# A change to a kernel

A Trainium2 kernel in Tile. Each change is traced through the code before it is run; then its result is given, and at the end why.

## The inputs

From the reference program:

~~~python
kernel_name = 'mk_conv_seq_d2_conv_nchw256_6d8f5b'
~~~

The reference program's inputs, by name, type and shape:

~~~text
x: float32 [4, 256, 64, 64]
L0_conv_wq: float32 [32, 256]
L0_conv_bq: float32 [32]
L0_conv_wk: float32 [32, 256]
L0_conv_bk: float32 [32]
L0_conv_wv: float32 [256, 256]
L0_conv_bv: float32 [256]
L0_conv_gamma: float32 [1]
L1_conv_gn1_w: float32 [256]
L1_conv_gn1_b: float32 [256]
L1_conv_f_w: float32 [96, 256]
L1_conv_f_b: float32 [96]
L1_conv_v_w: float32 [96, 256]
L1_conv_v_b: float32 [96]
L1_conv_proj_w: float32 [256, 96]
L1_conv_proj_b: float32 [256]
L1_conv_sim_alpha: float32 []
L1_conv_sim_beta: float32 []
L1_conv_ls1: float32 [256]
L1_conv_gn2_w: float32 [256]
L1_conv_gn2_b: float32 [256]
L1_conv_mlp_w1: float32 [1024, 256]
L1_conv_mlp_b1: float32 [1024]
L1_conv_mlp_w2: float32 [256, 1024]
L1_conv_mlp_b2: float32 [256]
L1_conv_ls2: float32 [256]
L1_conv_dw_w: float32 [256]
L1_conv_dw_g: float32 [256]
L1_conv_dw_b: float32 [256]
L1_conv_dw_m: float32 [256]
L1_conv_dw_v: float32 [256]
L1_conv_pw_w: float32 [256, 256]
L1_conv_pw_g: float32 [256]
L1_conv_pw_b: float32 [256]
L1_conv_pw_m: float32 [256]
L1_conv_pw_v: float32 [256]
~~~

## The kernel

This version passes the check below. Parts that the changes do not touch are left out, as marked.

~~~python
from contextlib import ExitStack
import concourse.bass as bass
import concourse.tile as tile
from concourse import mybir
from concourse.masks import make_identity
from concourse._compat import with_exitstack
F32 = mybir.dt.float32
AF = mybir.ActivationFunctionType
ALU = mybir.AluOpType
AX = mybir.AxisListType
P = 128
B, C, H, W = 4, 256, 64, 64
N = H * W
KC = C // P
NB = 512
NBLK = N // NB
XT = 1024
D = 32
HEADS, HD = 4, 24
ED = HEADS * HD
HID = 4 * C
GN_EPS = 1e-5
BN_EPS = 1e-3
L2_EPS = 1e-12
RG, GRP = 4, N // NB
LEAD, SLOTS = 9, 10
PC = [
# ... lines 28 to 30 left out
PV = {"b1": 0, "f_b": 8, "bq": 9, "bk": 10, "alpha": 11, "beta": 12, "gamma": 13}
NPV = 14
K_H4, K_H64, K_BD, K_POOL = 0, 4, 68, 164
NK = 676
# ... lines 35 to 52 left out
):
    nc = tc.nc
    PSUM = bass.MemoryType.PSUM
    const = ctx.enter_context(tc.tile_pool(name="const", bufs=1))
    big = ctx.enter_context(tc.tile_pool(name="big", bufs=1))
    spool = ctx.enter_context(tc.tile_pool(name="spool", bufs=N // XT + SLOTS))
    work = ctx.enter_context(tc.tile_pool(name="work", bufs=2))
    small = ctx.enter_context(tc.tile_pool(name="small", bufs=2))
    ps_s = ctx.enter_context(tc.tile_pool(name="ps_s", bufs=2, space=PSUM))
    ps_a = ctx.enter_context(tc.tile_pool(name="ps_a", bufs=1, space=PSUM))
    ps_m = ctx.enter_context(tc.tile_pool(name="ps_m", bufs=2, space=PSUM))
    def load_x(b, t):
        xb = x[b].rearrange("(k p) h w -> p k (h w)", p=P)
        xt = spool.tile([P, KC, XT], F32, tag="s", name=f"x_{b}_{t}")
        for k in range(KC):
            nc.sync.dma_start(out=xt[:, k, :], in_=xb[:, k, t * XT : (t + 1) * XT])
        return xt
    def loaded(name, ap, shape):
        t = const.tile(shape, F32, name=name)
        nc.sync.dma_start(out=t, in_=ap)
        return t
    wqk_s = const.tile([P, KC, 2, D], F32, name="wqk_s")
# ... lines 75 to 77 left out
    bqk_s = const.tile([P, 2], F32, name="bqk_s")
# ... lines 79 to 84 left out
    gbv = const.tile([P, KC], F32, name="gbv")
# ... lines 86 to 89 left out
    pool_w = const.tile([P, 8, 32], F32, name="pool_w")
# ... lines 91 to 94 left out
    wfv_l = spool.tile([P, KC, 2 * ED], F32, tag="s", name="wfv_l")
    nc.sync.dma_start(out=wfv_l, in_=wfv.rearrange("(k p) m -> p k m", p=P))
    mix = const.tile([P, KC, 2, 2 * ED + 32], F32, name="mix")
    for f in range(2):
        nc.gpsimd.tensor_copy(mix[:, :, f, 16 : 16 + 2 * ED], wfv_l)
    fvb = const.tile([P, 2 * ED], F32, name="fvb")
    nc.sync.dma_start(out=fvb[:, ED:], in_=v_b.partition_broadcast(P))
    wproj_s = const.tile([ED + 1, C], F32, name="wproj_s")
# ... lines 103 to 105 left out
    w1_s = loaded("w1_s", w1.rearrange("(k p) m -> p k m", p=P), [P, KC, HID])
    w2_s = loaded("w2_s", w2.rearrange("(k p) m -> p k m", p=P), [P, HID // P, C])
    wpw_s = loaded("wpw_s", wpw.rearrange("(k p) m -> p k m", p=P), [P, KC, C])
    ident = const.tile([P, P], F32, name="ident")
    make_identity(nc, ident)
    ones = const.tile([P, P], F32, name="ones")
    nc.gpsimd.memset(ones, 1.0)
    avg = const.tile([P, P], F32, name="avg")
    nc.gpsimd.memset(avg, 1.0 / P)
    left = const.tile([P, P], F32, name="left")
    nc.vector.tensor_tensor(left, ident, avg, ALU.subtract)
    rank = const.tile([P, 4], F32, name="rank")
    for m in range(4):
        nc.gpsimd.memset(rank[:, m : m + 1], 4.0 - m)
    def par(name, k=None):
        i = PC.index(name)
        return pc_s[:, :, i] if k is None else pc_s[:, k, i : i + 1]
    def pvc(name, p=P, off=0):
        i = PV[name] + off
        return pv_s[:p, i : i + 1]
    def rsqrt(dst, src, eps, meanwhile=lambda: None):
        nc.vector.tensor_scalar(dst, src, eps, None, ALU.add)
        nc.scalar.activation(dst, dst, AF.Sqrt)
        meanwhile()
        nc.vector.reciprocal(dst, dst)
    dw_d = const.tile([P, KC], F32, name="dw_d")
    dw_e = const.tile([P, KC], F32, name="dw_e")
    pw_s = const.tile([P, KC], F32, name="pw_s")
    pw_e = const.tile([P, KC], F32, name="pw_e")
    lsb1 = const.tile([P, KC], F32, name="lsb1")
    ab = const.tile([P, 2], F32, name="ab")
    fb_w = const.tile([ED, P], F32, name="fb_w")
    wf_t = const.tile([ED, C], F32, name="wf_t")
    W_A, W_CD = w1_s[:, 0, : HID // 2], w1_s[:, 0, HID // 2 :]
    W_B, W_D = w1_s[:, 1, : HID // 2], w1_s[:, 1, HID // 2 :]
    def derived():
        for s, e, g, v, m, b_ in (
            (dw_d, dw_e, "dw_g", "dw_v", "dw_m", "dw_b"),
            (pw_s, pw_e, "pw_g", "pw_v", "pw_m", "pw_b"),
        ):
            rsqrt(s, par(v), BN_EPS)
            nc.vector.tensor_tensor(s, s, par(g), ALU.mult)
            nc.vector.tensor_tensor(e, s, par(m), ALU.mult)
            nc.vector.tensor_tensor(e, par(b_), e, ALU.subtract)
        nc.vector.tensor_tensor(dw_d, dw_d, par("dw_w"), ALU.mult)
        nc.vector.tensor_tensor(lsb1, par("ls2"), par("mlp_b2"), ALU.mult)
        nc.vector.tensor_tensor(lsb1, lsb1, dw_d, ALU.mult)
        nc.vector.tensor_tensor(dw_e, dw_e, lsb1, ALU.add)
        nc.gpsimd.tensor_tensor(W_CD, W_CD, W_D, ALU.add)
        nc.gpsimd.tensor_scalar(W_D, W_D, -1.0, None, ALU.mult)
        nc.vector.tensor_scalar(gbv, gbv, pvc("gamma"), None, ALU.mult)
        nc.vector.tensor_scalar(ab, pv_s[:, PV["alpha"] : PV["alpha"] + 2], 0.5, None, ALU.mult)
        tps = ps_m.tile([P, NB], F32, tag="m", name="wf_p")
        for k in range(KC):
            nc.tensor.transpose(
                tps[:ED, k * P : (k + 1) * P], mix[:, k, 0, 16 : 16 + ED], ident
            )
        nc.tensor.matmul(tps[:, C : C + ED], fb_w, ident[:ED, :ED], start=True, stop=True)
        nc.vector.tensor_copy(wf_t, tps[:ED, :C])
        nc.vector.tensor_copy(fvb[:, :ED], tps[:, C : C + ED])
    probe = const.tile([P, 1], F32, name="probe")
    nc.gpsimd.memset(probe, 1.0)
    def table(f):
        nc.scalar.activation(probe, probe, f)
    def group_norm(b, which, stats, fill, meanwhile=lambda: None):
        nm = f"{which}_{b}"
        mv = small.tile([P, 2], F32, tag="mv", name=f"mv_{nm}")
        nc.vector.bn_aggr(mv, stats.rearrange("p i s -> p (i s)"))
        ps1 = ps_a.tile([P, NB], F32, tag="a0", name=f"gnm_{nm}")
        nc.tensor.matmul(ps1[:, 0:1], left, mv[:, 0:1], start=True, stop=True)
        nc.tensor.matmul(ps1[:, 1:2], avg, mv[:, 0:1], start=True, stop=True)
        fill(1)
        dv = small.tile([P, 2], F32, tag="dv", name=f"dv_{nm}")
        nc.vector.tensor_copy(dv, ps1[:, 0:2])
        nc.vector.scalar_tensor_tensor(
            mv[:, 1:2], dv[:, 0:1], dv[:, 0:1], mv[:, 1:2], ALU.mult, ALU.add
        )
        nc.vector.tensor_scalar(dv[:, 1:2], dv[:, 1:2], -1.0, None, ALU.mult)
        ps2 = ps_a.tile([P, NB], F32, tag="a1", name=f"gnv_{nm}")
        nc.tensor.matmul(ps2[:, 0:1], avg, mv[:, 1:2], start=True, stop=True)
        rstd = small.tile([P, 1], F32, tag="rstd", name=f"rstd_{nm}")
        rsqrt(rstd, ps2[:, 0:1], GN_EPS, meanwhile)
        fill(3 if which == "gn1" else 1)
        if which == "gn2":
            table(AF.Gelu_apprx_tanh)
        ga = small.tile([P, KC], F32, tag="ga", name=f"ga_{nm}")
        gb = small.tile([P, KC], F32, tag="gb", name=f"gb_{nm}")
        nc.vector.tensor_scalar(ga, par(f"{which}_w"), rstd, None, ALU.mult)
        nc.vector.scalar_tensor_tensor(gb, ga, dv[:, 1:2], par(f"{which}_b"), ALU.mult, ALU.add)
        return ga, gb
    def block(tiles, k, nb):
        o = (nb % 2) * NB
        return tiles[nb // 2][:, k, o : o + NB]
    class Parts:
        pass
    def attention(b, xs):
        own = {}
        stats = small.tile([P, 2 * NBLK, 6], F32, tag="stats", name=f"st1_{b}")
        cells = small.tile([P, KC, NBLK, 4], F32, tag="cells", name=f"cells_{b}")
        qs, slots, mxs, accs, tops, rdens, ts = {}, {}, {}, {}, {}, {}, {}
        def k_half(i):
            if i == 0:
                own["k"] = big.tile([P, GRP, P], F32, tag="k", name=f"k_{b}")
            ps = ps_m.tile([P, 2, 2, P], F32, tag="m", name=f"kp_{b}_{i}")
            for t in range(2):
                for k in range(KC):
                    for r in range(RG):
                        nc.tensor.matmul(
                            ps[r * D : (r + 1) * D, t],
                            wqk_s[:, k, 1],
                            xs[2 * i + t][:, k].rearrange("p (g r n) -> p r g n", g=2, r=RG)[:, r],
                            start=(k == 0),
                            stop=(k == KC - 1),
                        )
            nc.scalar.activation(
                own["k"][:, 4 * i : 4 * i + 4, :].rearrange("p (t g) n -> p t g n", t=2),
                ps,
                AF.Identity,
                bias=bqk_s[:, 1:2],
            )
        vps = {}
        def v_half(i):
            if i == 0:
                own["v"] = big.tile([P, N // P, C], F32, tag="v", name=f"v_{b}")
            if i % 2 == 0:
                vps[0] = ps_m.tile([P, 2, C], F32, tag="m", name=f"vp_{b}_{i // 2}")
# ... lines 232 to 242 left out
        def v_pair(i):
            v_half(2 * i)
            v_half(2 * i + 1)
        def q_four(i):
            ps = ps_m.tile([P, NB], F32, tag="m", name=f"qp_{b}_{i}")
            for k in range(KC):
                for r in range(RG):
                    nc.tensor.matmul(
                        ps[r * D : (r + 1) * D],
                        wqk_s[:, k, 0],
                        block(xs, k, 4 * i + r),
                        start=(k == 0),
                        stop=(k == KC - 1),
                    )
            own["q"] = work.tile([P, NB], F32, tag="q4", bufs=1, name=f"q4_{b}_{i}")
            nc.scalar.activation(own["q"], ps, AF.Identity, bias=bqk_s[:, 0:1])
        def q_block(nb, dma=nc.scalar):
            qs[nb] = work.tile([P, NB], F32, tag="q", name=f"q_{b}_{nb}")
            r = nb % 4
            for g in range(RG):
                dma.dma_start(
                    out=qs[nb][g * D : (g + 1) * D], in_=own["q"][r * D : (r + 1) * D]
                )
        def score(u, hooks=None, later=None):
            nb, g = divmod(u, GRP)
            q_s, k_s = qs[nb], own["k"]
            s = slots[u] = spool.tile([P, RG, NB], F32, tag="s", name=f"s_{b}_{u}")
            halves = [
                ps_s.tile([P, 2, NB], F32, tag="s", name=f"sc_{b}_{u}_{h}") for h in range(2)
            ]
            for r in range(RG):
                rows = slice(r * D, (r + 1) * D)
                nc.tensor.matmul(
                    halves[r // 2][:, r % 2, :], k_s[rows, g, :], q_s[rows, :], start=True, stop=True
                )
            if g == 0:
                tops[nb] = work.tile([P, 2, NB], F32, tag="top", bufs=1, name=f"top_{b}_{nb}")
            top = tops[nb]
            if hooks is not None:
                nc.scalar.copy(s[:, 0:2, :], halves[0])
                hooks.append(lambda: nc.scalar.copy(s[:, 2:4, :], halves[1]))
                for h in range(1 if g == 0 else 0, 2):
                    for i in range(2):
                        later.append(
                            lambda h=h, i=i: nc.vector.tensor_tensor(
                                top[:, i], s[:, i] if g == 0 else top[:, i], s[:, 2 * h + i], ALU.max
                            )
                        )
                return
            nc.scalar.copy(s[:, 0:2, :], halves[0])
            if g == 0:
                nc.vector.tensor_tensor(top, halves[1], s[:, 0:2, :], ALU.max)
            else:
                nc.vector.tensor_tensor(top, halves[1], top, ALU.max)
            nc.scalar.copy(s[:, 2:4, :], halves[1])
            if g:
                nc.vector.tensor_tensor(top, halves[0], top, ALU.max)
        def fold(nb):
            top = tops[nb]
            nc.vector.tensor_tensor(top[:, 0], top[:, 0], top[:, 1], ALU.max)
        def across(nb, tag="w", bufs=3):
            top = tops.pop(nb)
            tp = ps_m.tile([P, 4, P], F32, tag="m", name=f"tt_{b}_{nb}")
            for j in range(4):
                nc.tensor.transpose(tp[:, j, :], top[:, 0, j * P : (j + 1) * P], ident)
            mx = small.tile([P, 4], F32, tag="mx", name=f"mx_{b}_{nb}")
            nc.vector.tensor_reduce(mx, tp, AX.X, ALU.max)
            dg = work.tile([P, 4, P], F32, tag=tag, bufs=bufs, name=f"dg_{b}_{nb}")
            nc.vector.tensor_tensor(
                dg,
                ident.unsqueeze(1).to_broadcast([P, 4, P]),
                mx.unsqueeze(2).to_broadcast([P, 4, P]),
                ALU.mult,
            )
            return dg
        def spread(nb, dg):
            mxs[nb] = ps_m.tile([P, NB], F32, tag="m", name=f"mb_{b}_{nb}")
            nc.tensor.matmul(
                mxs[nb], ones, dg.rearrange("p j n -> p (j n)"), start=True, stop=True
            )
        def exps(u):
            nb, g = divmod(u, GRP)
            s = slots[u]
            if g == 0:
                accs[nb] = work.tile([P, 2, NB], F32, tag="acc", bufs=1, name=f"acc_{b}_{nb}")
            acc = accs[nb]
            for h in range(2):
                sh = s[:, 2 * h : 2 * h + 2, :]
                nc.vector.tensor_tensor(
                    sh, sh, mxs[nb].unsqueeze(1).to_broadcast([P, 2, NB]), ALU.subtract
                )
                nc.scalar.activation(sh, sh, AF.Exp)
            if g == 0:
                nc.gpsimd.tensor_tensor(acc, s[:, 0:2], s[:, 2:4], ALU.add)
            else:
                for h in range(2):
                    nc.gpsimd.tensor_tensor(acc, acc, s[:, 2 * h : 2 * h + 2], ALU.add)
        def weigh(u, av, quarter):
            g = u % GRP
            for c in range(KC):
                nc.tensor.matmul(
                    av[c],
                    own["v"][:, RG * g + quarter, c * P : (c + 1) * P],
                    slots[u][:, quarter, :],
                    start=(g == 0 and quarter == 0),
                    stop=(g == GRP - 1 and quarter == RG - 1),
                )
        def gather(nb):
            acc = accs.pop(nb)
            rdens[nb] = work.tile([P, NB], F32, tag="rden", bufs=1, name=f"rden_{b}_{nb}")
            nc.gpsimd.tensor_tensor(rdens[nb], acc[:, 0], acc[:, 1], ALU.add)
        def clear(nb, av):
            ts[nb] = work.tile([P, KC, NB], F32, tag="t", bufs=1, name=f"t_{b}_{nb}")
            nc.scalar.activation(ts[nb][:, 0], av[0], AF.Identity, scale=pvc("gamma"))
            nc.vector.tensor_scalar(ts[nb][:, 1], av[1], pvc("gamma"), None, ALU.mult)
        def total(nb):
            den = ps_m.tile([P, NB], F32, tag="m", name=f"den_{b}_{nb}")
            nc.tensor.matmul(den, ones, rdens[nb], start=True, stop=True)
            nc.scalar.copy(rdens[nb], den)
        def inverse(nb, pieces):
            for i in pieces:
                r = rdens[nb][:, i * P : (i + 1) * P]
                nc.vector.reciprocal(r, r)
        def add(nb):
            t_s, rden = ts.pop(nb), rdens.pop(nb)
            nc.gpsimd.tensor_tensor(
                t_s, t_s, rden.unsqueeze(1).to_broadcast([P, KC, NB]), ALU.mult
            )
            o = (nb % 2) * NB
            yb = xs[nb // 2][:, :, o : o + NB]
            nc.gpsimd.tensor_tensor(yb, yb, t_s, ALU.add)
        def seen(nb):
            for c in range(KC):
                nc.vector.bn_stats(stats[:, 2 * nb + c, :], block(xs, c, nb))
        def pooled(nb):
            o = (nb % 2) * NB
            nc.vector.tensor_reduce(
                cells[:, :, nb, :],
                xs[nb // 2][:, :, o : o + NB].rearrange("p k (h a w) -> p k a h w", h=8, a=4),
                AX.XY,
                ALU.add,
            )
        units = NBLK * GRP
        half = {}
        def alone():
            nc.vector.tensor_scalar(fb_w, ones[:ED], pvc("f_b", ED), None, ALU.mult)
            k_half(0)
            q_four(0)
            q_block(0, nc.gpsimd)
            q_block(1, nc.gpsimd)
            for i in range(4):
                v_pair(i)
            for u in range(GRP):
                if u == RG - 1:
                    k_half(1)
                hooks, maxima = [], []
                score(u, hooks, maxima)
                for f in hooks + maxima:
                    f()
                v_pair(u + 4)
            fold(0)
            for i in range(GRP + 4, GRP + 6):
                v_pair(i)
            half["dg"] = across(0)
            v_pair(GRP + 6)
            spread(0, half["dg"])
            v_pair(GRP + 7)
            exps(0)
            score(GRP)
        def maximum():
            half["dg"] = across(0, "rden", 1)
        def first():
            spread(0, half["dg"])
        at = {(u, 0): u + LEAD for u in range(units - LEAD)}
        if b:
            for i in range(6):
                del at[i, 0]
            at.update({divmod(3 * i + 2, RG): GRP + i for i in range(7)})
        def due(u, quarter):
            p = at.get((u, quarter))
            if p is not None:
                score(p)
                if p % GRP == GRP - 1:
                    fold(p // GRP)
        def weighting(ahead, fill, early):
            dg, av = None, None
            biased = {u: (i // KC, i % KC) for i, u in enumerate((3, 4, 5, 6, 20, 28, 36, 44))}
            for u in range(units):
                nb, g = divmod(u, GRP)
                more = nb + 1 < NBLK
                if g == 0:
                    av = [
                        ps_a.tile([P, NB], F32, tag=f"a{c}", name=f"av{c}_{b}_{nb}")
# ... lines 436 to 487 left out
            den = ps_m.tile([P, NB], F32, tag="m", name=f"den_{b}_{nb}")
# ... lines 489 to 497 left out
            t_s = work.tile([P, KC, NB], F32, tag="t", bufs=1, name=f"t_{b}_{nb}")
            rec = t_s[:, 1, :P]
            nc.vector.reciprocal(rec, den[:, :P])
            inv = ps_m.tile([P, NB], F32, tag="m", name=f"inv_{b}_{nb}")
            for j in range(4):
# ... lines 503 to 508 left out
                )
            rden = rdens[nb]
            nc.scalar.copy(rden, inv)
            fill(6)
            for c in range(KC):
                yb = block(xs, c, nb)
                nc.vector.tensor_tensor(t_s[:, c], av[c], rden, ALU.mult)
                nc.vector.scalar_tensor_tensor(
                    yb, t_s[:, c], pvc("gamma"), yb, ALU.mult, ALU.add
                )
            seen(nb)
            return stats, cells, lambda: pooled(nb)
        parts = Parts()
        parts.xs, parts.alone, parts.weighting = xs, alone, weighting
        parts.score, parts.fold, parts.q_block = score, fold, q_block
        parts.maximum, parts.first, parts.exps = maximum, first, exps
        parts.projections = [lambda i=i: v_half(i) for i in range(N // P)]
        parts.projections[26:26] = [lambda: k_half(0), lambda: q_four(0), lambda: k_half(1)]
        return parts
    h64_q = h64[:ED].rearrange("p (q h m) -> p q h m", q=4, h=HEADS)
    def cluster(b, ys, stats, cells, rest, fill):
        pool = small.tile([P, KC, 4, 4], F32, tag="pool", bufs=1, name=f"pool_{b}")
        def pooling():
            rest()
            rows = cells.rearrange("p k (r two) a -> p k r two a", two=2)
            nc.vector.tensor_tensor(pool, rows[:, :, :, 0], rows[:, :, :, 1], ALU.add)
            nc.vector.tensor_scalar(pool, pool, 1.0 / 256, None, ALU.mult)
        ga, gb = group_norm(b, "gn1", stats, fill, pooling)
        xns = {}
        def norm(nb):
            xns[nb] = xn = work.tile(
                [P, KC, NB], F32, tag=("t", "acc")[nb % 2], bufs=1, name=f"xn1_{b}_{nb}"
            )
            for k in range(KC):
                dst = xn[:, k, :].rearrange("p (f h w) -> p f h w", f=2, h=8)
                src = block(ys, k, nb).rearrange("p (h f w) -> p f h w", h=8, f=2)
                a, s = ga[:, k : k + 1], gb[:, k : k + 1]
                if nb < 2 and k == 0:
                    nc.vector.tensor_scalar(dst, src, a, s, ALU.mult, ALU.add)
                else:
                    nc.scalar.activation(dst, src, AF.Identity, scale=a, bias=s)
        for k in range(KC):
            nc.vector.tensor_scalar(
                pool[:, k], pool[:, k], ga[:, k : k + 1], gb[:, k : k + 1], ALU.mult, ALU.add
            )
        pcen = ps_a.tile([P, NB], F32, tag="a0", name=f"pcen_{b}")
# ... lines 555 to 562 left out
        cen = small.tile([P, 2, 2, 2, 2], F32, tag="cen", bufs=1, name=f"cen_{b}")
# ... lines 564 to 572 left out
        scr = work.tile([P, 2 * NB], F32, tag="top", bufs=1, name=f"scr_{b}")
# ... lines 574 to 588 left out
        wc = ps_a.tile([P, 4, 64], F32, tag="a1", name=f"wc_{b}")
        lens = ps_a.tile([P, NB], F32, tag="a0", name=f"len_{b}")
        nc.tensor.matmul(lens[:, :64], ones[:ED], cbd[:ED, 1], start=True, stop=True)
        for k in range(KC):
            nc.tensor.matmul(
                wc[:, k, :], wf_t[:, k * P : (k + 1) * P], cbd[:ED, 0], start=True, stop=True
            )
        nc.tensor.matmul(wc[:, 2, :], fb_w, cbd[:ED, 0], start=True, stop=True)
        rsqrt(crn, lens[:, :64], L2_EPS)
        crn_f = crn.rearrange("p (a f s) -> p f a s", a=2, f=2)
        for f, o in enumerate((0, 16 + 2 * ED)):
            nc.vector.tensor_tensor(
                mix[:, :, :, o : o + 16],
# ... lines 602 to 605 left out
        dot_b = small.tile([P, 64], F32, tag="dotb", bufs=1, name=f"dotb_{b}")
        nc.vector.tensor_tensor(dot_b, wc[:, 2], crn, ALU.mult)
        norm(1)
        fill(1)
        vf = [
            spool.tile([P, 2, 4, 2 * ED], F32, tag="s", name=f"vf_{b}_{i}") for i in range(4)
        ]
        prns = [small.tile([P, 64], F32, tag="prn", name=f"prn_{b}_{f}") for f in range(2)]
        sgs = [work.tile([P, NB // 2], F32, tag="w", bufs=3, name=f"sg_{b}_{f}") for f in range(2)]
        sim = spool.tile([P, 8, 4, 32], F32, tag="s", name=f"sim_{b}")
        nc.gpsimd.memset(sim[:, :, :, 16:], 0.0)
        nc.gpsimd.memset(sim[:, :, :, 16:17], 1.0)
        def folded(t):
            return t.rearrange("p (q j s) -> p q j s", q=2, j=8)
        def quad(t):
            return t.rearrange("p (c m) -> p c m", m=4)
        def over_m(t):
            return t.unsqueeze(2).to_broadcast([P, 64, 4])
        def similar(f, meanwhile=lambda: None):
            sg = sgs[f]
            rsqrt(prns[f], prns[f], L2_EPS, meanwhile)
            nc.vector.tensor_tensor(quad(sg), quad(sg), over_m(prns[f]), ALU.mult)
            nc.scalar.activation(sg, sg, AF.Tanh, scale=ab[:, 0:1], bias=ab[:, 1:2])
            if f == 0:
                table(AF.Sqrt)
        def largest(f):
            sg, o, best = sgs[f], oh[:, f * 256 : (f + 1) * 256], bests[f]
            nc.vector.tensor_scalar(sg, sg, 0.5, 0.5, ALU.mult, ALU.add)
            nc.vector.tensor_reduce(best, quad(sg), AX.X, ALU.max)
            nc.vector.tensor_tensor(quad(o), quad(sg), over_m(best), ALU.is_equal)
            nc.vector.tensor_tensor(
                quad(o), quad(o), rank.unsqueeze(1).to_broadcast([P, 64, 4]), ALU.mult
            )
        def weights(f):
            sg, o, best = sgs[f], oh[:, f * 256 : (f + 1) * 256], bests[f]
            nc.vector.tensor_reduce(best, quad(o), AX.X, ALU.max)
            nc.vector.tensor_tensor(quad(o), quad(o), over_m(best), ALU.is_equal)
            own = slice(2 * f, 2 * f + 2)
            s = sim[:, :, own, :16].rearrange("p j q s -> p q j s")
            nc.vector.tensor_tensor(s, folded(sg), folded(o), ALU.mult)
        later = {6: lambda: similar(0), 7: lambda: (largest(0), weights(0))}
        def heads(nb):
            fh, o = nb // 4, nb % 4
            f = vf[nb // 2][:, nb % 2, :, :ED]
            (nc.gpsimd if nb < NBLK - 1 else nc.vector).tensor_tensor(f, f, f, ALU.mult)
            nc.vector.tensor_reduce(
                prns[fh].rearrange("p (q j h) -> p q j h", q=2, j=8)[:, :, 2 * o : 2 * o + 2],
                f.rearrange("p (g j) (h e) -> p g j h e", g=2, h=HEADS),
                AX.X,
                ALU.add,
            )
        for nb in range(NBLK):
# ... lines 658 to 663 left out
            ps = ps_s.tile([P, 2, 2, C], F32, tag="s", name=f"fv_{b}_{nb}")
# ... lines 665 to 674 left out
            for g in range(2):
# ... lines 676 to 683 left out
                nc.vector.tensor_tensor(
                    folded(sgs[fh])[:, g, 2 * o : 2 * o + 2],
                    ps[:, g, :, d0 : d0 + 16],
                    dot_b[:, q * 16 : (q + 1) * 16].unsqueeze(1).to_broadcast([P, 2, 16]),
                    ALU.add,
                )
            if nb:
                heads(nb - 1)
        agg_p = ps_a.tile([P, NB], F32, tag="a0", name=f"agg_{b}")
        def summed(w, first):
            for j in range(8):
                for q in range(4):
                    nc.tensor.matmul(
                        agg_p[q * 32 : (q + 1) * 32, :ED],
                        w(j, q),
                        vf[2 * (q // 2) + j // 4][:, (j // 2) % 2, 2 * (q % 2) + j % 2, ED:],
                        start=(first and j == 0),
                        stop=(not first and j == 7),
                    )
        fill(2)
        summed(lambda j, q: pool_w[:, j], True)
        heads(NBLK - 1)
        similar(1, lambda: fill(2))
        fill(3)
        table(AF.Sqrt)
        largest(1)
        weights(1)
        cnt_p = ps_a.tile([P, NB], F32, tag="a1", name=f"cnt_{b}")
        ohs = oh.rearrange("p (q j s) -> p q j s", q=4, j=8)
        for j in range(8):
            nc.tensor.matmul(
                cnt_p[:ED, :64].rearrange("p (q s) -> p q s", q=4),
                ones[:, :ED],
# ... lines 717 to 719 left out
            )
        summed(lambda j, q: sim[:, j, q, :], False)
        nc.scalar.copy(sums, agg_p[:, :ED])
        nc.vector.tensor_scalar(rc[:ED], cnt_p[:ED, :64], 1.0, None, ALU.add)
        nc.vector.reciprocal(rc[:ED], rc[:ED])
        nc.vector.tensor_tensor(rc[:ED], rc[:ED], h64[:ED], ALU.mult)
        sim_t = work.tile([P, 2, NB], F32, tag="t", bufs=1, name=f"simt_{b}")
        def turned(hb):
            tp = ps_s.tile([P, 2, NB], F32, tag="s", name=f"tp_{b}_{hb}")[:, 0, :]
            for j in range(4):
                nc.tensor.transpose(
                    tp[:, j * P : (j + 1) * P],
                    sim[:, 4 * hb + j].rearrange("p q s -> p (q s)"),
                    ident,
                )
            nc.scalar.copy(sim_t[:, hb], tp)
        turned(0)
        aggt = ps_a.tile([P, NB], F32, tag="a1", name=f"aggt_{b}")
# ... lines 738 to 747 left out
        gp = ps_a.tile([P, NB], F32, tag="a0", name=f"gp_{b}")
# ... lines 749 to 755 left out
        g_s = work.tile([P, C], F32, tag="acc", bufs=1, name=f"g_{b}")
        nc.scalar.copy(g_s, gp[:, :C])
        fill(1)
        stats2 = small.tile([P, 2 * NBLK, 6], F32, tag="stats", name=f"st2_{b}")
        pieces = {}
        def seen(hb, c):
            for q in range(4):
                nc.vector.bn_stats(stats2[:, 4 * q + 2 * hb + c, :], pieces[hb, c, q])
        def products(hb, c, qs):
            if c == 0:
                two = [
                    ps_s.tile([P, 2, NB], F32, tag="s", name=f"op_{b}_{hb}_{c}_{f}")
# ... lines 768 to 770 left out
            else:
                ops = {
                    q: ps_a.tile([P, NB], F32, tag=f"a{q % 2}", name=f"op_{b}_{hb}_{c}_{q}")
                    for q in qs
                }
            for q in qs:
                rows = slice(q * 32, (q + 1) * 32)
                nc.tensor.matmul(
                    ops[q],
                    g_s[rows, c * P : (c + 1) * P],
                    sim_t[rows, hb, :],
                    start=True,
                    stop=True,
                )
            for q in qs:
                y = pieces[hb, c, q] = ys[2 * (q // 2) + hb][:, c, :].rearrange(
                    "p (h f w) -> p f h w", h=16, f=2
                )[:, q % 2]
                if c == 0:
                    nc.vector.scalar_tensor_tensor(
                        y,
                        ops[q].rearrange("p (h w) -> p h w", h=16),
                        par("ls1", c),
                        y,
                        ALU.mult,
                        ALU.add,
                    )
                else:
                    add = work.tile([P, NB], F32, tag="w", bufs=3, name=f"cl_{b}_{hb}_{q}")
                    nc.scalar.activation(add, ops[q], AF.Identity, scale=par("ls1", c))
                    nc.gpsimd.tensor_tensor(
                        y, add.rearrange("p (h w) -> p h w", h=16), y, ALU.add
                    )
        products(0, 0, range(4))
        products(0, 1, (0, 1))
        seen(0, 0)
        fill(2)
        products(0, 1, (2, 3))
        fill(2)
        products(1, 0, range(4))
        products(1, 1, (0, 1))
        fill(2)
        products(1, 1, (2, 3))
        seen(0, 1)
        seen(1, 0)
        seen(1, 1)
        fill(5)
        return stats2
    def mlp(b, ys, stats2, fill, nxt):
        w_bcd, w_bac, w_abcd = (
            work.tile([P, HID // 2], F32, tag="w", bufs=3, name=f"{n}_{b}")
            for n in ("w_bcd", "w_bac", "w_abcd")
        )
        nc.gpsimd.tensor_tensor(w_abcd, W_CD, W_A, ALU.subtract)
        nc.gpsimd.tensor_tensor(w_bac, w_abcd, W_D, ALU.add)
        nc.gpsimd.tensor_tensor(w_bcd, W_B, w_abcd, ALU.subtract)
        ga, gb = group_norm(b, "gn2", stats2, fill)
        fill(N)
        ob = out[b].rearrange("(k p) h w -> p k (h w)", p=P)
        pairs = {}
        HB = NB // 2
        def norm(nb, eng):
            pairs[nb] = pr = spool.tile([P, 2, KC, NB], F32, tag="s", name=f"xn2_{b}_{nb}")
            def scaled(k):
                nc.vector.tensor_scalar(
                    pr[:, 0, k, :],
                    block(ys, k, nb),
                    ga[:, k : k + 1],
                    gb[:, k : k + 1],
                    ALU.mult,
                    ALU.add,
                )
            e, f, g, h = quarters(pr[:, 0])
            t2, t4, t3, _ = quarters(pr[:, 1])
            scaled(0)
            eng.tensor_tensor(f, f, e, ALU.subtract)
            scaled(1)
            eng.tensor_tensor(t2, h, f, ALU.subtract)
            eng.tensor_tensor(t3, e, t2, ALU.subtract)
            eng.tensor_tensor(t4, t2, g, ALU.subtract)
        def quarters(t):
            return t[:, 0, :HB], t[:, 0, HB:], t[:, 1, :HB], t[:, 1, HB:]
        def last(nb):
            zs = pairs.pop(nb)
            ps = ps_s.tile([P, 2, NB], F32, tag="s", name=f"pw_{b}_{nb}")
            for c in range(KC):
                for k in range(KC):
                    nc.tensor.matmul(
                        ps[:, c, :],
                        wpw_s[:, k, c * P : (c + 1) * P],
                        zs[:, 1, k, :],
                        start=(k == 0),
                        stop=(k == KC - 1),
                    )
            def out_c(c):
                o_s = zs[:, 0, c, :]
                nc.scalar.activation(
                    o_s, ps[:, c, :], AF.Relu, scale=pw_s[:, c : c + 1], bias=pw_e[:, c : c + 1]
                )
                nc.sync.dma_start(out=ob[:, c, nb * NB : (nb + 1) * NB], in_=o_s)
            for c in range(KC):
                hooks.append(lambda c=c: out_c(c))
# ... lines 873 to 876 left out
        def product(out, w, j, x):
            nc.tensor.matmul(out, w[:, j * P : (j + 1) * P], x, start=True, stop=True)
        def second(nb, acc, hs, j):
            for i in range(2):
                jj = j + HID // P // 2 * i
                for c in range(KC):
                    yield nc.tensor.matmul(
                        acc[c],
                        w2_s[:, jj, c * P : (c + 1) * P],
                        hs[:, i],
                        start=(j == 0 and i == 0),
                        stop=(j == HID // P // 2 - 1 and i == 1),
                    )
        def first(nb, j, todo):
            e, f, g, h = quarters(pairs[nb][:, 0])
            t2, t4, t3, _ = quarters(pairs[nb][:, 1])
            hs = work.tile([P, 2, NB], F32, tag=("t", "acc")[j % 2], bufs=1, name=f"hs_{b}_{nb}_{j}")
            h1, h2, h3, h4 = quarters(hs)
            u = ps_m.tile([P, NB], F32, tag="m", name=f"hu_{b}_{nb}_{j}")[:, :HB]
            p = ps_m.tile([P, NB], F32, tag="m", name=f"hp_{b}_{nb}_{j}")[:, :HB]
            q = ps_s.tile([P, 2, NB], F32, tag="s", name=f"hq_{b}_{nb}_{j}")[:, 0, :HB]
            act = AF.Gelu_apprx_tanh
            lo, hi = pvc("b1", P, j), pvc("b1", P, j + 4)
            def gelu(dst, src, bias):
                nc.scalar.activation(dst, src, act, bias=bias)
            def mo(n):
                for _ in range(n):
                    next(todo, None)
            def plus(dst, ps, term):
                nc.vector.tensor_tensor(dst, ps, term, ALU.add)
            product(p, W_A, j, e)
            nc.scalar.copy(h1, p)
            product(u, w_abcd, j, t2)
            plus(h2, u, h1)
            hook()
            rest(2 if nb == NBLK - 1 and j == 3 else 1)
            mo(1)
            product(q, W_CD, j, f)
            product(u, w_bac, j, t3)
            plus(h3, u, h2)
            product(p, W_B, j, g)
            plus(h4, q, h3)
            plus(h2, q, h2)
            gelu(h4, h4, hi)
            plus(h1, p, h1)
            gelu(h1, h1, lo)
            mo(1)
            product(u, W_D, j, t4)
            plus(h3, u, h3)
            gelu(h3, h3, hi)
            if nb == NBLK - 1 and j == 3:
                rest(1)
            mo(1)
            product(q, w_bcd, j, h)
            plus(h2, q, h2)
            gelu(h2, h2, lo)
            rest(1)
            mo(1)
            return hs
        def finish(nb, acc):
            def relu(c):
                nc.scalar.activation(
                    pairs[nb][:, 1, c, :],
                    block(ys, c, nb),
                    AF.Relu,
                    scale=dw_d[:, c : c + 1],
                    bias=dw_e[:, c : c + 1],
                )
            for c in range(KC):
                yb = block(ys, c, nb)
                nc.vector.scalar_tensor_tensor(
                    yb, acc[c], par("ls2", c), yb, ALU.mult, ALU.add
                )
                hooks.append(lambda c=c: relu(c))
        hooks, maxima = [], []
        def hook():
            while hooks:
                hooks.pop(0)()
        def rest(n):
            for _ in range(min(n, len(maxima))):
                maxima.pop(0)()
        acc, todo = None, iter(())
        for nb in range(NBLK):
            for j in range(4):
                hs = first(nb, j, todo)
                if j == 0:
                    if nb:
                        finish(nb - 1, acc)
                    acc = [
                        ps_a.tile([P, NB], F32, tag=f"a{c}", name=f"mo{c}_{b}_{nb}")
                        for c in range(KC)
                    ]
                if j == 1:
                    if nb:
                        last(nb - 1)
                    if nb + 1 < NBLK:
                        norm(nb + 1, nc.gpsimd)
                if j == 2 and nxt:
                    nxt.score(nb, hooks, maxima)
                todo = second(nb, acc, hs, j)
        for _ in range(2):
            next(todo)
        if nxt:
            nxt.fold(0)
            nxt.maximum()
        table(AF.Exp)
        for _ in todo:
            pass
        if nxt:
            nxt.first()
        finish(NBLK - 1, acc)
        hook()
        if nxt:
            nxt.exps(0)
        last(NBLK - 1)
        hook()
    def filler(todo):
        def fill(n):
            for _ in range(min(n, len(todo))):
                todo.pop(0)()
        return fill
    with tc.manual_schedule():
        here = attention(0, xs0)
        here.alone()
        for b in range(B):
            xs1 = []
            nxt = attention(b + 1, xs1) if b + 1 < B else None
            def ahead():
                if nxt and len(xs1) < N // XT:
                    xs1.append(load_x(b + 1, len(xs1)))
            fill = filler(list(nxt.projections) if nxt else [])
            stats, cells, rest = here.weighting(ahead, fill, (lambda: None) if b else derived)
            stats2 = cluster(b, here.xs, stats, cells, rest, fill)
            mlp(b, here.xs, stats2, fill, nxt)
            here = nxt
def _laid_out(i):
    import numpy as np
    f = np.float32
    def T(a):
        return np.ascontiguousarray(np.asarray(a).T)
    l0 = {k[len("L0_conv_") :]: np.asarray(v) for k, v in i.items() if k.startswith("L0_conv_")}
    l1 = {k[len("L1_conv_") :]: np.asarray(v) for k, v in i.items() if k.startswith("L1_conv_")}
    wqk = np.zeros((C, 2, P), f)
    pv = np.zeros((P, NPV), f)
    for r in (0, 64):
        wqk[:, 0, r : r + D] = l0["wq"].T
        wqk[:, 1, r : r + D] = l0["wk"].T
        pv[r : r + D, PV["bq"]] = l0["bq"]
        pv[r : r + D, PV["bk"]] = l0["bk"]
        pv[r + D, PV["bk"]] = 1.0
    pv[:, 0:8] = l1["mlp_b1"].reshape(HID // P, P).T
    pv[:ED, PV["f_b"]] = l1["f_b"]
    pv[:, PV["alpha"]] = l1["sim_alpha"]
    pv[:, PV["beta"]] = l1["sim_beta"]
    pv[:, PV["gamma"]] = l0["gamma"][0]
    cst = np.zeros((P, NK), f)
    head = np.arange(ED) // HD
    h4 = (head[:, None] == np.arange(HEADS)[None, :]).astype(f)
    cst[:ED, K_H4 : K_H4 + HEADS] = h4
    cst[:ED, K_H64 : K_H64 + 64] = np.tile(np.repeat(h4, 4, axis=1), (1, 4))
    cst[:ED, K_BD : K_BD + ED] = head[:, None] == head[None, :]
    pw = (np.arange(P) % 32) // 16
    ph = (np.arange(32) % 8) // 4
    m = 2 * ph[None, :] + pw[:, None]
    pool = (m[:, :, None, None] == np.arange(4)) / f(256)
    cst[:, K_POOL : K_POOL + NB] = np.broadcast_to(pool, (P, 32, HEADS, 4)).reshape(P, NB)
    return {
        "x": np.ascontiguousarray(i["x"]),
        "wqk": wqk,
        "wv": T(l0["wv"]),
        "wfv": np.concatenate([T(l1["f_w"]), T(l1["v_w"])], axis=1),
        "wproj": T(l1["proj_w"]),
        "w1": T(l1["mlp_w1"]),
        "w2": T(l1["mlp_w2"]),
        "wpw": T(l1["pw_w"]),
        "pc": np.stack([l1[n] for n in PC], axis=1),
        "pv": pv,
        "bv": np.ascontiguousarray(l0["bv"]),
        "v_b": np.ascontiguousarray(l1["v_b"]),
        "consts": cst,
    }
def kernel(**inputs):
# ... lines 1059 to 1062 left out
    for name, a in _laid_out(inputs).items():
        arrays[f"in_{name}"] = a
        args.append(
            nc.dram_tensor(f"in_{name}", a.shape, mybir.dt.from_np(a.dtype), kind="ExternalInput").ap()
        )
    args.append(nc.dram_tensor("out_0", (B, C, H, W), F32, kind="ExternalOutput").ap())
# ... lines 1069 to 1073 left out
~~~

## The check

Each version is built for the chip and then run in the instruction-level simulator with its race detector on. The run must end, and the outputs must be finite and agree with the reference within bounds. A version can fail by a data race, a semaphore race, a deadlock, NaN or inf, wrong values, a read of memory that it has not written, or a refusal by the build. The simulator fills memory that was never written with NaN and refuses most reads of bytes that still belong to an earlier tile. Tile gives a tile its slot at its first write; tiles of one tag take their slots in the order in which the code first writes them, while other ready work may be reordered; a deadlock over slots is found when the kernel is built. The race detector takes semaphore waits and drains, with what follows from them, as order. Queue order serves between TensorE's matmuls and transposes, except in the row-tile case below; on another engine it does not order a compute instruction's write after an earlier compute instruction's read, whatever the distance. It also counts as data races, when nothing orders them, two engines on one PSUM bank and 32-partition quadrant, reads included; two matmuls from different row tiles of one tiling mode into one bank and quadrant; and two Pool instructions in which different Q7 cores both read or both write the same 16 partitions, the cores being counted from each operand's start partition. A wait on an engine's compute instruction covers its earlier compute instructions. Most reads of SBUF or PSUM bytes last written under another tensor's name are refused, padding included.

## Change 1, to the kernel above

~~~diff
--- before.py
+++ after.py
@@ -163,6 +163,7 @@
         nc.tensor.matmul(tps[:, C : C + ED], fb_w, ident[:ED, :ED], start=True, stop=True)
         nc.vector.tensor_copy(wf_t, tps[:ED, :C])
         nc.vector.tensor_copy(fvb[:, :ED], tps[:, C : C + ED])
+    gab = const.tile([P, 2 * KC], F32, name="gab")
     probe = const.tile([P, 1], F32, name="probe")
     nc.gpsimd.memset(probe, 1.0)
     def table(f):
@@ -300,14 +301,14 @@
         def fold(nb):
             top = tops[nb]
             nc.vector.tensor_tensor(top[:, 0], top[:, 0], top[:, 1], ALU.max)
-        def across(nb, tag="w", bufs=3):
+        def across(nb, tag="w2"):
             top = tops.pop(nb)
             tp = ps_m.tile([P, 4, P], F32, tag="m", name=f"tt_{b}_{nb}")
             for j in range(4):
                 nc.tensor.transpose(tp[:, j, :], top[:, 0, j * P : (j + 1) * P], ident)
             mx = small.tile([P, 4], F32, tag="mx", name=f"mx_{b}_{nb}")
             nc.vector.tensor_reduce(mx, tp, AX.X, ALU.max)
-            dg = work.tile([P, 4, P], F32, tag=tag, bufs=bufs, name=f"dg_{b}_{nb}")
+            dg = work.tile([P, 4, P], F32, tag=tag, bufs=1, name=f"dg_{b}_{nb}")
             nc.vector.tensor_tensor(
                 dg,
                 ident.unsqueeze(1).to_broadcast([P, 4, P]),
@@ -410,7 +411,7 @@
             exps(0)
             score(GRP)
         def maximum():
-            half["dg"] = across(0, "rden", 1)
+            half["dg"] = across(0, "rden")
         def first():
             spread(0, half["dg"])
         at = {(u, 0): u + LEAD for u in range(units - LEAD)}
@@ -526,7 +527,7 @@
         parts.projections[26:26] = [lambda: k_half(0), lambda: q_four(0), lambda: k_half(1)]
         return parts
     h64_q = h64[:ED].rearrange("p (q h m) -> p q h m", q=4, h=HEADS)
-    def cluster(b, ys, stats, cells, rest, fill):
+    def cluster(b, ys, stats, cells, rest, fill, gelu):
         pool = small.tile([P, KC, 4, 4], F32, tag="pool", bufs=1, name=f"pool_{b}")
         def pooling():
             rest()
@@ -611,7 +612,9 @@
             spool.tile([P, 2, 4, 2 * ED], F32, tag="s", name=f"vf_{b}_{i}") for i in range(4)
         ]
         prns = [small.tile([P, 64], F32, tag="prn", name=f"prn_{b}_{f}") for f in range(2)]
-        sgs = [work.tile([P, NB // 2], F32, tag="w", bufs=3, name=f"sg_{b}_{f}") for f in range(2)]
+        sgs = [
+            work.tile([P, NB // 2], F32, tag=f"w{f}", bufs=1, name=f"sg_{b}_{f}") for f in range(2)
+        ]
         sim = spool.tile([P, 8, 4, 32], F32, tag="s", name=f"sim_{b}")
         nc.gpsimd.memset(sim[:, :, :, 16:], 0.0)
         nc.gpsimd.memset(sim[:, :, :, 16:17], 1.0)
@@ -624,9 +627,11 @@
         def similar(f, meanwhile=lambda: None):
             sg = sgs[f]
             rsqrt(prns[f], prns[f], L2_EPS, meanwhile)
+            table(AF.Gelu_apprx_tanh)
             nc.vector.tensor_tensor(quad(sg), quad(sg), over_m(prns[f]), ALU.mult)
             nc.scalar.activation(sg, sg, AF.Tanh, scale=ab[:, 0:1], bias=ab[:, 1:2])
             if f == 0:
+                gelu(0)
                 table(AF.Sqrt)
         def largest(f):
             sg, o, best = sgs[f], oh[:, f * 256 : (f + 1) * 256], bests[f]
@@ -704,6 +709,7 @@
         summed(lambda j, q: pool_w[:, j], True)
         heads(NBLK - 1)
         similar(1, lambda: fill(2))
+        gelu(1)
         fill(3)
         table(AF.Sqrt)
         largest(1)
@@ -796,7 +802,9 @@
                         ALU.add,
                     )
                 else:
-                    add = work.tile([P, NB], F32, tag="w", bufs=3, name=f"cl_{b}_{hb}_{q}")
+                    add = work.tile(
+                        [P, NB], F32, tag=f"w{(4 * hb + q) % 3}", bufs=1, name=f"cl_{b}_{hb}_{q}"
+                    )
                     nc.scalar.activation(add, ops[q], AF.Identity, scale=par("ls1", c))
                     nc.gpsimd.tensor_tensor(
                         y, add.rearrange("p (h w) -> p h w", h=16), y, ALU.add
@@ -816,10 +824,94 @@
         seen(1, 1)
         fill(5)
         return stats2
-    def mlp(b, ys, stats2, fill, nxt):
+    def late_block(b, y, gab):
+        nb = NBLK - 1
+        ob = out[b].rearrange("(k p) h w -> p k (h w)", p=P)
+        held = {}
+        def begin():
+            held["x"] = spool.tile([P, 2, KC, NB], F32, tag="s", name=f"xl_{b}")
+            held["y"] = spool.tile([P, 2, KC, NB], F32, tag="s", name=f"yl_{b}")
+            for k in range(KC):
+                nc.gpsimd.tensor_copy(held["y"][:, 0, k], y[k])
+                nc.scalar.activation(
+                    held["x"][:, 0, k],
+                    y[k],
+                    AF.Identity,
+                    scale=gab[:, k : k + 1],
+                    bias=gab[:, KC + k : KC + k + 1],
+                )
+            x = held["x"]
+            nc.gpsimd.tensor_tensor(x[:, 1, 0], x[:, 0, 0], x[:, 0, 1], ALU.subtract)
+        def hidden(j):
+            return held["h", j // 4][:, j % 4]
+        def first(j, k):
+            if k == 0:
+                if j % 4 == 0:
+                    held["h", j // 4] = spool.tile([P, 4, NB], F32, tag="s", name=f"hl_{b}_{j}")
+                held["p"] = ps_m.tile([P, NB], F32, tag="m", name=f"hlp_{b}_{j}")
+            x = held["x"]
+            nc.tensor.matmul(
+                held["p"],
+                w1_s[:, k, j * P : (j + 1) * P],
+                x[:, 1, 0] if k and j >= 4 else x[:, 0, k],
+                start=(k == 0),
+                stop=(k == KC - 1),
+            )
+            if k:
+                nc.scalar.activation(hidden(j), held["p"], AF.Identity, bias=pvc("b1", P, j))
+        def gelu(i):
+            for j in range(4 * i, 4 * i + 4):
+                nc.scalar.activation(hidden(j), hidden(j), AF.Gelu_apprx_tanh)
+        def second(j, c):
+            if j == 0:
+                held["a", c] = ps_m.tile([P, NB], F32, tag="m", name=f"mol_{b}_{c}")
+            nc.tensor.matmul(
+                held["a", c],
+                w2_s[:, j, c * P : (c + 1) * P],
+                hidden(j),
+                start=(j == 0),
+                stop=(j == HID // P - 1),
+            )
+            if j == HID // P - 1:
+                t = work.tile([P, NB], F32, tag=f"w{c}", bufs=1, name=f"tl_{b}_{c}")
+                nc.scalar.activation(t, held["a", c], AF.Identity, scale=par("ls2", c))
+                nc.gpsimd.tensor_tensor(held["y"][:, 0, c], held["y"][:, 0, c], t, ALU.add)
+                nc.scalar.activation(
+                    held["x"][:, 1, c],
+                    held["y"][:, 0, c],
+                    AF.Relu,
+                    scale=dw_d[:, c : c + 1],
+                    bias=dw_e[:, c : c + 1],
+                )
+        def last(c, k):
+            if k == 0:
+                held["p"] = ps_m.tile([P, NB], F32, tag="m", name=f"pwl_{b}_{c}")
+            x = held["x"]
+            nc.tensor.matmul(
+                held["p"],
+                wpw_s[:, k, c * P : (c + 1) * P],
+                x[:, 1, k],
+                start=(k == 0),
+                stop=(k == KC - 1),
+            )
+            if k:
+                nc.scalar.activation(
+                    x[:, 0, c],
+                    held["p"],
+                    AF.Relu,
+                    scale=pw_s[:, c : c + 1],
+                    bias=pw_e[:, c : c + 1],
+                )
+                nc.sync.dma_start(out=ob[:, c, nb * NB : (nb + 1) * NB], in_=x[:, 0, c])
+        todo = [lambda j=j, k=k: first(j, k) for j in range(8) for k in range(KC)]
+        todo += [lambda j=j, c=c: second(j, c) for j in range(8) for c in range(KC)]
+        todo += [lambda: None]
+        todo += [lambda c=c, k=k: last(c, k) for c in range(KC) for k in range(KC)]
+        return begin, todo, gelu
+    def mlp(b, ys, stats2, fill, nxt, blocks):
         w_bcd, w_bac, w_abcd = (
-            work.tile([P, HID // 2], F32, tag="w", bufs=3, name=f"{n}_{b}")
-            for n in ("w_bcd", "w_bac", "w_abcd")
+            work.tile([P, HID // 2], F32, tag=f"w{i}", bufs=1, name=f"{n}_{b}")
+            for i, n in enumerate(("w_bcd", "w_bac", "w_abcd"))
         )
         nc.gpsimd.tensor_tensor(w_abcd, W_CD, W_A, ALU.subtract)
         nc.gpsimd.tensor_tensor(w_bac, w_abcd, W_D, ALU.add)
@@ -909,7 +1001,7 @@
             product(u, w_abcd, j, t2)
             plus(h2, u, h1)
             hook()
-            rest(2 if nb == NBLK - 1 and j == 3 else 1)
+            rest(2 if nb == blocks - 1 and j == 3 else 1)
             mo(1)
             product(q, W_CD, j, f)
             product(u, w_bac, j, t3)
@@ -924,7 +1016,7 @@
             product(u, W_D, j, t4)
             plus(h3, u, h3)
             gelu(h3, h3, hi)
-            if nb == NBLK - 1 and j == 3:
+            if nb == blocks - 1 and j == 3:
                 rest(1)
             mo(1)
             product(q, w_bcd, j, h)
@@ -956,7 +1048,11 @@
             for _ in range(min(n, len(maxima))):
                 maxima.pop(0)()
         acc, todo = None, iter(())
-        for nb in range(NBLK):
+        if blocks == NBLK:
+            at = {(u, 2): u for u in range(GRP)}
+        else:
+            at = {(u, 2): u for u in range(5)} | {(5, 0): 5, (6, 1): 6, (6, 2): 7}
+        for nb in range(blocks):
             for j in range(4):
                 hs = first(nb, j, todo)
                 if j == 0:
@@ -966,17 +1062,18 @@
                         ps_a.tile([P, NB], F32, tag=f"a{c}", name=f"mo{c}_{b}_{nb}")
                         for c in range(KC)
                     ]
+                if nxt and (nb, j) in at:
+                    nxt.score(at[nb, j], hooks, maxima)
                 if j == 1:
                     if nb:
                         last(nb - 1)
-                    if nb + 1 < NBLK:
+                    if nb + 1 < blocks:
                         norm(nb + 1, nc.gpsimd)
-                if j == 2 and nxt:
-                    nxt.score(nb, hooks, maxima)
                 todo = second(nb, acc, hs, j)
         for _ in range(2):
             next(todo)
         if nxt:
+            rest(len(maxima))
             nxt.fold(0)
             nxt.maximum()
         table(AF.Exp)
@@ -984,12 +1081,20 @@
             pass
         if nxt:
             nxt.first()
-        finish(NBLK - 1, acc)
+        finish(blocks - 1, acc)
         hook()
         if nxt:
             nxt.exps(0)
-        last(NBLK - 1)
+        last(blocks - 1)
         hook()
+        if blocks < NBLK:
+            y = []
+            for k in range(KC):
+                y.append(work.tile([P, NB], F32, tag=f"w{k}", bufs=1, name=f"y_{b}_{k}"))
+                nc.gpsimd.tensor_copy(y[k], block(ys, k, NBLK - 1))
+            nc.gpsimd.tensor_copy(gab[:, :KC], ga)
+            nc.gpsimd.tensor_copy(gab[:, KC:], gb)
+            return late_block(b, y, gab)
     def filler(todo):
         def fill(n):
             for _ in range(min(n, len(todo))):
@@ -998,16 +1103,20 @@
     with tc.manual_schedule():
         here = attention(0, xs0)
         here.alone()
+        late = None
         for b in range(B):
-            xs1 = []
+            xs1, begun = [], []
             nxt = attention(b + 1, xs1) if b + 1 < B else None
             def ahead():
                 if nxt and len(xs1) < N // XT:
                     xs1.append(load_x(b + 1, len(xs1)))
-            fill = filler(list(nxt.projections) if nxt else [])
+                elif late and not begun:
+                    begun.append(begin())
+            begin, todo, gelu = late or (None, list(nxt.projections) if nxt else [], lambda i: None)
+            fill = filler(todo)
             stats, cells, rest = here.weighting(ahead, fill, (lambda: None) if b else derived)
-            stats2 = cluster(b, here.xs, stats, cells, rest, fill)
-            mlp(b, here.xs, stats2, fill, nxt)
+            stats2 = cluster(b, here.xs, stats, cells, rest, fill, gelu)
+            late = mlp(b, here.xs, stats2, fill, nxt, NBLK - (b == B - 2))
             here = nxt
 def _laid_out(i):
     import numpy as np
~~~

### Trace

1. Hunks, in order.
 - `gab`: const [P,4] F32, 16 bytes per partition.
 - `across`: `dg` moves to tag "w2", bufs=1. `maximum` keeps "rden".
 - `cluster` takes `gelu`.
 - `sgs` move to tags w0 and w1.
 - `similar` adds a table probe and `gelu(0)`; `gelu(1)` follows `similar(1, ...)`.
 - `cl_` tiles use tag `w{(4*hb+q)%3}`.
 - New `late_block`: tag "s" in spool, "m" in ps_m, w0/w1.
 - `mlp`: weights on w0, w1, w2; `blocks`; score table `at`; `rest(len(maxima))`; at the end `y` in w0/w1, `gab` filled and `late_block` returned.
 - Main loop: `late`, `begun`, `NBLK - (b == B - 2)`.

2. Space. Tag "w" had three 2 KiB slots. Tags w0, w1 and w2 have one each, and each holds a 2 KiB tile at its largest. Only the 16 bytes of `gab` are new, so growth is negligible.

3. Which batch is shortened? With B=4, b=2 gets 8-1=7 blocks and the others get 8. `late` is None for b=0..2. At b=3 `nxt` is None, so `ahead` reaches `begun.append(begin())`, and `fill` runs the 37 late items. Block 7 of batch 2 is written by `last` in `late_block(2, ...)`, to `ob[:, c, 3584:4096]`. Every output block has one writer.

4. Arithmetic of the late block. `derived` leaves W_CD = C+D and W_D = -D. For j≥4 the code computes (C+D)x0 + (-D)(x0-x1) = C·x0 + D·x1, since `x[:, 1, 0]` is x0-x1. For j<4 it uses W_A, W_B with x0, x1. The bias columns b1+j match `lo`/`hi`. `t` is ls2·acc, added to y, then Relu with dw_d and dw_e, the same as `finish`. The mlp_b2 term is already inside dw_e. Values agree.

5. Are the late inputs kept? `y[k]` is copied by Pool from `block(ys, k, 7)`, which no block of the shortened loop changes, and `gab` is copied from ga, gb. All three are named tiles written before `begin` reads them. y0 waits on w_bcd's last matmul and y1 on w_bac's, both traced earlier. In the next weighting `dg` uses w2, so it cannot collide with y0 or y1. The operands are SBUF on Pool and ACT, with [P,1] scale and bias: legal.

6. Spool slots in mlp(2): 4+10=14.
 - Score 5 at (5,0): scores 0..5 (6), xs1 (4), ys[2..3] (2), pairs 4 and 5 (2) = 14.
 - At (5,1) `norm(6)` asks for one more, while pair 4 still awaits `out_c`: 15. Is that a cycle? DVE `scaled(0)` waits for pair 4's output DMA. That needs ACT `out_c`, run by `hook()` in `first(5, 2)`. On ACT only `copy(h1, p)` stands before it, which needs PE `product(p, W_A, j, e)` and an hs slot whose readers were consumed in `first(5, 1)`. The PE matmuls of `last(4)` are earlier, and their Relu inputs ran in `first(5, 1)`. Nothing in this chain needs a later DVE instruction. ACT and PE work is ready and may go ahead, so DVE merely waits.
 - Score 6 at (6,1): ys[2] is freed by the relu hooks; 7+4+1+2=14.
 - Score 7 at (6,2): pair 5 leaves after its hooked DMA; 8+4+1+1=14.

7. PSUM around the moved scores. At (6,1) `score(6)` takes both ps_s slots and `last(5)` asks for a third tile. `halves[0]` is copied at once by ACT, so that slot frees. `halves[1]` is copied in the hook of `first(6, 2)`, before `product(q, ...)` is traced. No cycle.

8. Maxima. `hook()` stands before each `rest`, so s[:,2:4] is written before a maximum reads it. Scores 6 and 7 add 8 entries. `first(6, 2)` takes 2, `first(6, 3)` takes 4, and `rest(len(maxima))` drains the remainder before `fold(0)`.

9. Tag order in cluster. cl_ tags run 0,1,2,0 then 1,2,0,1. Each add is consumed by the Pool instruction beside it. w_abcd (w2), w_bac (w1) and w_bcd (w0) wait for those Pool reads, which come earlier. sg0/sg1 wait for `begin`'s reads of y. The call sites of `ahead` lie in omitted lines of weighting.

10. Fill counts, the delicate point. Items 0..15 are `first`, 16..31 `second`, 32 nothing, 33..36 `last`. Printed fills: weighting 6, gn1 1+3, 1, 2, 2 = 15 before `gelu(1)`; then 3+1+2+2+2+5 = 30 at the end of cluster; gn2 1+1, then `fill(N)`. Call the fills in omitted lines h.
 - `gelu(0)` needs 8 items: 11 are printed.
 - `gelu(1)` needs 16, so at least one omitted fill must precede it; up to 24 is harmless, as those seconds read hidden 0..3.

11. Could t of `second(7, 1)` be requested after w_bac holds w1? It is item 31, so cluster must have consumed 32: h≥2. With h=1, ACT would wait on w1 inside gn2's first fill, ahead of the Sqrt and gelu instructions that lead to w_bac's last use: a deadlock. With h≥2, t precedes w_bac and is read by Pool at once. Omitted lines decide. The empty item 32 keeps `last(0, 0)` from being queued straight after the Relu it needs. This remains the main doubt.

12. PSUM of the late work. mol_0 and mol_1 hold both ps_m slots through items 16..31. The printed cluster code uses ps_a and ps_s only. The mlp's u and p come after `fill(N)`, when all late tiles have their readers. Spool in cluster(3): xs 4, xl, yl, two hl, four vf, sim = 13 of 14.

13. Races. New accesses go through named tiles, so semaphores order them. Pool copies and adds use all 128 partitions from 0, each core keeping its own 16, as the Trainium skill's GPSIMD page maps them. Late matmuls start at partition 0 with full tiles, and ACT reads of PSUM follow the stopping matmul.

14. Weighing. No printed line gives a certain fault. The riskiest new access is t on w1 against w_bac. It closes only if cluster drains 32 items, so the line that should close it is `fill(5)` at cluster's end, given omitted fills. Next is the fifteenth spool tile at (5,1), closed by `hook()` in `first(5, 2)`. If it fails, a deadlock over a slot is the likely form. The forecast is a pass with reserve.

Verdict before the run: it passes the check (chance of passing: 62 in 100).

### Result

The version passed the check. It also gave the right result on a Trainium2 chip.

## Why change 1 passed

A near version deadlocked:

~~~text
DeadlockException: Deadlock detected!
Tile s_3_6_10827 (needed by I-10834, InstTensorCopy from kernel.py::283) is waiting for a slot of tag 's' of pool 'spool' (bufs=14); all of that tag's slots are held by s_3_0_10073, s_3_1_10215, s_3_2_10358, s_3_3_10501, s_3_4_10644, s_3_5_10715, x_2_2_5741, x_2_3_5760, x_3_0_9263, x_3_1_9282, x_3_2_9301, x_3_3_9320, xn2_2_5_10606, xn2_2_6_10760.
Tile hq_2_6_0_10838 (needed by I-10846, InstMatmult from kernel.py::970) is waiting for a slot of tag 's' of pool 'ps_s' (bufs=2); all of that tag's slots are held by sc_3_6_0_10828, sc_3_6_1_10829.
[cut]
~~~

From that version to this one:

~~~diff
--- before.py
+++ after.py
@@ -1052,5 +1052,5 @@
             at = {(u, 2): u for u in range(GRP)}
         else:
-            at = {(u, 2): u for u in range(5)} | {(5, 0): 5, (5, 3): 6, (6, 2): 7}
+            at = {(u, 2): u for u in range(5)} | {(5, 0): 5, (6, 1): 6, (6, 2): 7}
         for nb in range(blocks):
             for j in range(4):
@@ -1063,4 +1063,6 @@
                         for c in range(KC)
                     ]
+                if nxt and (nb, j) in at:
+                    nxt.score(at[nb, j], hooks, maxima)
                 if j == 1:
                     if nb:
@@ -1068,10 +1070,9 @@
                     if nb + 1 < blocks:
                         norm(nb + 1, nc.gpsimd)
-                if nxt and (nb, j) in at:
-                    nxt.score(at[nb, j], hooks, maxima)
                 todo = second(nb, acc, hs, j)
         for _ in range(2):
             next(todo)
         if nxt:
+            rest(len(maxima))
             nxt.fold(0)
             nxt.maximum()
~~~

The tightest place is `spool` tag 's' (14 slots) around `score` 6 in the shortened batch 2. In the near version `(5, 3): 6` asked for `s_3_6` while six score tiles, four `x_3` tiles, `x_2_2`, `x_2_3`, `xn2_2_5` and `xn2_2_6` held all 14, as the message lists.

`x_2_2` is last read by block 5's `relu` hooks and `xn2_2_5` by `last(5)`, both after `first(6, 0, ...)`. That call's `q` (`hq_2_6_0`) needed a 'ps_s' slot, and both were held by `sc_3_6_0` and `sc_3_6_1`. The first copy out of them (likely I-10834) waited for `s_3_6`: a cycle. Rule, from the message and the code: the last reader of the slot's holder must not depend on work that waits for the new tile.

`(6, 1): 6` places the score after `first(6, 1, ...)`, whose `hook()` runs those relus. Then 6+4+1+2=13 slots are held and `s_3_6` is the 14th. Score 7 follows `first(6, 2, ...)`, which hooks out pair 5.

The score now also precedes `last(5)`; what that move alone does is not run. `rest(len(maxima))` takes the two maxima left over: 4-2+4-4.

The trace in hindsight. The forecast was right. Step 6 decided it: "ys[2] is freed by the relu hooks; 7+4+1+2=14" is the count that the near version missed at `(5, 3)`. Its fifteenth tile at (5,1) is also settled, since the message shows `xn2_2_6` already holding a slot. Step 7's ps_s order and step 8's leftover of two recount correctly. Step 14 ranked w1 highest, although the spool slot was the proven danger. Steps 10 and 11 rested on left-out lines of `weighting` and `cluster`: printed fills give 15 before `gelu(1)` and 30 by the end. The pass settles that the unseen fills suffice; the deadlock predicted for h=1 is not run.

To carry over. When a prefetching step moves earlier or later in a loop over a full slot pool, list the tag's holders at that call and check that the last reader of the one to be freed is issued before anything that waits on the new tile's own PSUM source.
